# A change to a kernel

A Trainium2 kernel in raw Bass. Each change is traced through the code before it is run; then its result is given, and at the end why.

## The inputs

From the reference program:

~~~python
kernel_name = 'mk_hybrid_d1_jaxref_r8_982b76'
~~~

The reference program's inputs, by name, type and shape:

~~~text
L0_attn_a_x: float32 [4, 512, 128]
L0_attn_a_Wq: float32 [128, 128]
L0_attn_a_bq: float32 [128]
L0_attn_a_Wk: float32 [128, 128]
L0_attn_a_bk: float32 [128]
L0_attn_a_Wv: float32 [128, 128]
L0_attn_a_bv: float32 [128]
L0_attn_a_Wo: float32 [128, 128]
L0_attn_a_bo: float32 [128]
L0_attn_b_norm_g: float32 [128]
L0_attn_b_norm_b: float32 [128]
L0_attn_b_Wconcept: float32 [128, 128]
L0_attn_b_bconcept: float32 [128]
L0_attn_b_Wcg: float32 [128, 128]
L0_attn_b_bcg: float32 [128]
L0_attn_b_Wfg: float32 [64, 128]
L0_attn_b_bfg: float32 [64]
L0_attn_b_Wtg: float32 [1, 128]
L0_attn_b_btg: float32 [1]
L0_attn_b_Wband: float32 [4, 128]
L0_attn_b_bband: float32 [4]
L0_attn_b_Wsp: float32 [128, 128]
L0_attn_b_freq_importance: float32 [64]
L0_attn_b_log_decay: float32 [64]
L0_attn_b_frequencies: float32 [64]
L0_attn_b_dt: float32 [64]
L0_attn_b_Wgate: float32 [128, 128]
L0_attn_b_bgate: float32 [128]
L0_attn_b_Wfs: float32 [128, 128]
L0_attn_b_output_scale: float32 [1]
L0_attn_b_norm2_g: float32 [128]
L0_attn_b_norm2_b: float32 [128]
L0_attn_b_W1: float32 [512, 128]
L0_attn_b_b1: float32 [512]
L0_attn_b_W2: float32 [128, 512]
L0_attn_b_b2: float32 [128]
L0_ffn_W1: float32 [8, 512, 128]
L0_ffn_W2: float32 [8, 128, 512]
L0_ffn_Wr: float32 [8, 128]
~~~

## The kernel

This version passes the check below. Parts that the changes do not touch are left out, as marked.

~~~python
import math
from contextlib import ExitStack
import concourse.bass as bass
import numpy as np
from concourse import mybir
ALU = mybir.AluOpType
ACT = mybir.ActivationFunctionType
AX = mybir.AxisListType
F32 = mybir.dt.float32
BF16 = mybir.dt.bfloat16
I32 = mybir.dt.int32
U32 = mybir.dt.uint32
P = 128
B, S, D = 4, 512, 128
NT = B * S // P
TPB = S // P
EPS = 1e-5
ROUND = 12582912.0
NE, DFF = 8, 512
FT = DFF // P
NSLOT = (2 * NT * P + NE * (P - 1)) // P
GT = TPB
NG = NT // GT
# ... lines 24 to 26 left out
FIRST = (0, full_tiles(NG - 2), full_tiles(NG - 1), NSLOT)
STAGES = len(STAGE_GROUPS)
REGION = B * S + P
MW_PIECES = 4
ROW = D + 1
class Carver:
    def __init__(self, whole):
        self.whole, self.at = whole, 0
# ... lines 35 to 45 left out
    def __init__(self, engine, semaphore, base=0):
        self.engine, self.semaphore, self.count, self.base = engine, semaphore, 0, base
# ... lines 48 to 53 left out
    def link(self, instruction):
        self.did(instruction)
        self.settle()
# ... lines 57 to 61 left out
    def sem(name):
        made.append(nc.alloc_semaphore(f"{tag}_{name}"))
        return made[-1]
# ... lines 65 to 74 left out
def over_slot_tiles(engine, step, steps=NSLOT + 3, begin=0):
# ... lines 76 to 82 left out
class Router:
    def __init__(self, nc, ctx, c, mw, pads, xs_dram, s_weights):
        def sb(name, shape, dt=F32):
            return ctx.enter_context(nc.sbuf_tensor(f"r_{name}", shape, dt))
# ... lines 87 to 91 left out
        self.rows = sb("rows", [P, 2, NT, ROW])
        self.xnT = sb("xnT", [P, GT * P])
        self.lg = sb("lg", [P, NT, NE])
# ... lines 95 to 100 left out
        self.before = sb("before", [P, NT + 1, NE], BF16)
        self.pos = sb("pos", [P, NT, NE])
        self.mine = sb("mine", [P, NT, 2, NE])
        self.slot = sb("slot", [P, NT, 2])
# ... lines 105 to 121 left out
    def begin(self, sem, x, bank_t, bank_r, bank_n):
        self.x, self.bank_t = x, bank_t
        self.logit_sums = lambda g: bank_r(g)[:, 0:GT * NE]
# ... lines 125 to 129 left out
        self.s_number = sem("row_numbers")
        self.s_xn = sem("router_rows")
# ... lines 132 to 138 stand in the diff
        self.s_gap = sem("gap")
        self.s_egap = sem("exp_gap")
        self.s_gate = sem("expert_gates")
        self.s_slot = sem("slots")
# ... lines 143 to 152 left out
    def moments(self, dve, g, tiles=range(GT)):
        ch = self.chain
# ... lines 155 to 161 left out
    def rescale(self, dve, g, tiles=range(GT)):
        dve.wait_ge(self.s_rstd, g + 1)
        for t in tiles:
            n = g * GT + t
            dve.tensor_scalar(self.rows[:, 0, n, 0:D], self.x[:, n, :], self.mv[:, n, 0:1], self.rstd[:, n:n + 1],
                              ALU.subtract, ALU.mult).then_inc(self.s_xn, 1)
    def normalize(self, dve, g):
        self.rescale(dve, g)
    def highest(self, dve, g, src, k):
        ch, ts = self.chain, slice(g * GT, (g + 1) * GT)
# ... lines 172 to 175 left out
    def first_of(self, dve, g, k):
        ch, ts = self.chain, slice(g * GT, (g + 1) * GT)
        work, first = self.work[:, ts, :], self.first[:, ts]
        ch.link(dve.tensor_reduce(first, work, AX.X, ALU.max))
        ch.link(dve.tensor_tensor(self.oh[:, k, ts, :], work, bc(first, NE, 2), ALU.is_equal))
    def choice(self, dve, g, part):
        ch, ts = self.chain, slice(g * GT, (g + 1) * GT)
# ... lines 183 to 190 stand in the diff
            ch.link(dve.scalar_tensor_tensor(self.rest[:, ts, :], self.oh[:, 0, ts, :], -3e38, self.lg[:, ts, :],
                                             ALU.mult, ALU.add))
# ... lines 193 to 195 left out
        else:
            ch.link(dve.tensor_tensor(self.chosen[:, ts, :], self.oh[:, 0, ts, :], self.oh[:, 1, ts, :], ALU.add))
            for t in range(g * GT, (g + 1) * GT):
                m = dve.tensor_tensor(self.before[:, t + 1, :], self.before[:, t, :], self.chosen[:, t, :], ALU.add)
# ... lines 200 to 205 stand in the diff
    def second_choice(self, dve, g):
# ... lines 207 to 212 stand in the diff
        ch, ts = self.chain, slice(g * GT, (g + 1) * GT)
        dve.wait_ge(self.s_rank, g + 1)
        ch.link(dve.tensor_tensor(self.pos[:, ts, :], self.rank_sums(g).rearrange("p (t e) -> p t e", e=NE),
                                  bc(self.c["region"][:, :], GT, 1), ALU.add))
        for k in range(2):
            ch.did(dve.tensor_tensor(self.mine[:, ts, k, :], self.oh[:, k, ts, :], self.pos[:, ts, :], ALU.mult))
        ch.settle()
        ch.link(dve.tensor_reduce(self.slot[:, ts, :], self.mine[:, ts, :, :], AX.X, ALU.add))
        dve.tensor_copy(self.sloti[:, ts, :], self.slot[:, ts, :]).then_inc(self.s_slot, 1)
    def plan(self, dve, s):
        ch, c, tiles, taken = self.chain, self.c, self.tiles, self.taken
        at, last = slice(FIRST[s], FIRST[s + 1]), s == STAGES - 1
# ... lines 225 to 255 left out
        ch, gap, gate = self.chain, self.gap, self.gate
# ... lines 257 to 262 left out
    def inverse_root(self, pool, g):
        ts = slice(g * GT, (g + 1) * GT)
        pool.wait_ge(self.s_mv, (g + 1) * GT)
        pool.tensor_scalar(self.std[:, ts], self.mv[:, ts, 1], EPS, None, ALU.add).then_inc(self.s_var, 1)
        pool.wait_ge(self.s_var, g + 1)
        pool.tensor_tensor(self.rstd[:, ts], self.std[:, ts], self.c["minus_half"][:, 0, :], ALU.pow).then_inc(self.s_rstd, 1)
    def copies(self, act, g):
        self.copy_T(act, g)
        self.copy_rows(act, g)
    def copy_T(self, act, g):
        act.wait_ge(self.s_t, g + 1)
# ... lines 274 to 279 stand in the diff
                       ACT.Copy).then_inc(self.s_copy, 1)
    def gap_exponentials(self, act):
        act.wait_ge(self.s_gap, 1)
        act.activation(self.egap[:, :], self.gap[:, :], ACT.Exp).then_inc(self.s_egap, 1)
    def transposes(self, pe, g):
        pe.wait_ge(self.s_xn, GT * g + GT)
        if g:
            pe.wait_ge(self.s_tc, g)
        for t in range(GT):
            mm = pe.transpose(self.bank_t(g)[:, t * P:(t + 1) * P], self.rows[:, 0, GT * g + t, 0:D],
                              self.c["ident"][:, :])
        mm.then_inc(self.s_t, 1)
    def logits(self, pe, g):
        pe.wait_ge(self.s_weights, 16)
        pe.wait_ge(self.s_tc, g + 1)
        if g:
            pe.wait_ge(self.s_slot, g)
        for t in range(GT):
            mm = pe.matmul(self.logit_sums(g)[:, t * NE:(t + 1) * NE], self.xnT[:, t * P:(t + 1) * P],
                           self.mw["wr"][:, :], start=True, stop=True)
        mm.then_inc(self.s_lg, 1)
    def ranks(self, pe, g):
        flat = lambda a: a.rearrange("p a b -> p (a b)")
        pe.wait_ge(self.s_ch, g + 1)
        pe.matmul(self.rank_sums(g), self.c["before_bf"][:, :], flat(self.chosen[:, g * GT:(g + 1) * GT, :]),
                  start=True, stop=False)
        pe.matmul(self.rank_sums(g), self.c["ones_bf"][:, :], flat(self.before[:, g * GT:(g + 1) * GT, :]),
                  start=False, stop=True).then_inc(self.s_rank, 1)
    def totals(self, pe, s):
        pe.wait_ge(self.s_slot, STAGE_GROUPS[s])
        if s:
            pe.wait_ge(self.s_off, 2 * s)
        pe.matmul(self.total_sums(s), self.c["ones_bf"][:, :], self.before[:, STAGE_GROUPS[s] * GT, :], start=True,
                  stop=True).then_inc(self.s_total, 1)
# ... lines 314 to 321 left out
    def rows_written(self, sp, s, pads=NE):
# ... lines 323 to 330 left out
    def scatter(self, pool, g, k, tiles=range(GT)):
        pool.wait_ge(self.s_slot, g + 1)
        if k:
            pool.wait_ge(self.s_copy, g + 1)
        else:
            pool.wait_ge(self.s_xn, (g + 1) * GT)
        for t in tiles:
            n = g * GT + t
            pool.indirect_dma_start(self.xs_dram[:, :], bass.IndirectOffsetOnAxis(self.sloti[:, n, k:k + 1], 0),
                                    self.rows[:, k, n, :], None).then_inc(self.s_scat, 16)
# ... lines 341 to 344 left out
        self.ps, self.x, self.c, self.mw, self.router = ps, x, c, mw, router
# ... lines 346 to 486 left out
def last_experts(nc, experts, out):
    with ExitStack() as ctx:
        sem = phase_semaphores(nc, ctx, "moe1")
# ... lines 490 to 494 left out
        def _(dve):
# ... lines 496 to 498 left out
        def _(act):
# ... lines 500 to 503 left out
        def _(pe):
            over_slot_tiles(pe, lambda i, u: experts.tensor(pe, i, u))
        @block.sync
        def _(sp):
# ... lines 508 to 511 left out
        def _(pool):
            over_slot_tiles(pool, lambda i, u: experts.results(pool, i, u), NSLOT + 4)
            experts.add_first(pool)
NH, DH = 16, 8
HG = 4
UNITS = B * NH // HG
GROUPS = NH // HG
MROW = 9 * DH
KROWS = MROW + 2
SLOTS = 7
FREED = slice(2, 6)
MASKED = -1e30
WIDTH = [S - P * k for k in range(TPB)]
def attention(nc, ps, x, x_rows, c, consts, att, parts_dram, router, turns, experts, store, load_moe_weights, load_ssm_weights):
    with ExitStack() as ctx:
        def sb(name, shape, dt=F32):
            return ctx.enter_context(nc.sbuf_tensor(f"at_{name}", shape, dt))
        sem = phase_semaphores(nc, ctx, "at")
        w = {k: sb(f"w_{k}", list(v.shape)) for k, v in att.items()}
        hats = sb("hats", [P, 2, SLOTS, HG, S], BF16)
        hatq, hatk = hats[:, 0, :, :, :], hats[:, 1, :, :, :]
        vall = sb("vall", [P, NT, D])
        pt = store[:, 0:20 * S].rearrange("p (a k n) -> p a k n", a=2, k=5)
        vext = sb("vext", [P, TPB, NH, 32])
        mx = sb("mx", [P, 2, TPB, HG])
# ... lines 537 to 541 left out
        on = sb("on", [P, TPB, D])
# ... lines 543 to 562 left out
        s_mv, s_std, s_xn, s_t, s_xc = sem("moments"), sem("std"), sem("xn"), sem("xnT_psum"), sem("xnT_copied")
        s_pr, s_rot, s_v = sem("projected"), sem("rotated"), sem("values")
        s_full, s_p0, s_r1, s_p1, s_p2 = (sem(f"split{k}") for k in range(5))
        s_store = [sem(f"parts_stored{b}") for b in range(B)]
        s_hat = [sem(f"hat{i}") for i in range(SLOTS)]
        s_a, s_ar, s_b, s_e = sem("a_psum"), sem("a_max"), sem("b_psum"), sem("b_exp")
        s_pv, s_oc, s_vx, s_fill = sem("pv"), sem("o_copied"), sem("values_placed"), sem("fill")
# ... lines 570 to 580 stand in the diff
        idle = Carver(router.rows[:, :, :, :].rearrange("p k t o -> p (k t o)"))
        angle_temp = idle.take(4 * (TPB + 1) * NF)
        bias_temp = [idle.take(TOK)[0:3, :] for k in range(2)]
        early, late_q, late_k = Carver(vall[:, :, :].rearrange("p t d -> p (t d)")), \
            Carver(hatq[:, FREED, :, :].bitcast(F32).rearrange("p s h t -> p (s h t)")), \
            Carver(hatk[:, FREED, :, :].bitcast(F32).rearrange("p s h t -> p (s h t)"))
        home = {"w1": late_q, "hT": late_q, "ytok": late_k}
# ... lines 588 to 619 stand in the diff
                pe.wait_ge(s_xn, TPB * (b + 1))
                if b >= 2:
                    pe.wait_ge(s_xc, b - 1)
                for t in range(TPB):
                    mm = pe.transpose(ps[:, b % 2, t * P:(t + 1) * P], xn[:, b % 2, t, :], c["ident"][:, :])
                mm.then_inc(s_t, 1)
            def project(b):
                pe.wait_ge(s_xc, b + 1)
                for m in range(4):
                    if b:
                        pe.wait_ge(s_rot, 4 * (b - 1) + m + 1)
# ... lines 631 to 634 left out
                for t in range(TPB):
                    mm = pe.matmul(ps[:, 6 + b % 2, t * P:(t + 1) * P], xnT[:, b % 2, t * P:(t + 1) * P],
# ... lines 637 to 647 stand in the diff
                    mm = pe.matmul(bankA(n)[:, col + t * P:col + (t + 1) * P], c["ident_bf"][:, :],
# ... lines 649 to 666 stand in the diff
                        pe.wait_ge(s_oc, u)
                    if g == 0:
                        pe.wait_ge(s_vx, b + 1)
                for h in range(HG):
                    chunk, col = PLACE[h, t]
                    mm = pe.matmul(bankO[32 * h:32 * h + 32, t * P:S], vext[:, t, HG * g + h, :],
                                   pt[:, u % 2, chunk, col:col + WIDTH[t]],
                                   start=(t == 0), stop=(t == TPB - 1), skip_group_check=True)
                if t == TPB - 1:
                    mm.then_inc(s_pv, 1)
# ... lines 677 to 703 stand in the diff
                    pe.wait_ge(s_tc, 6 * b + r - 1)
                if r == 5 and b == 0:
                    pe.wait_ge(s_wo, 32)
                for t in range(TPB):
                    to = dst[:, t * P:(t + 1) * P]
                    if r < 4:
                        mm = pe.transpose(to, oT(GROUPS * b + t)[:, r * P:(r + 1) * P], c["ident"][:, :])
                    elif r == 4:
                        mm = pe.transpose(to, on[:, t, :], c["ident"][:, :])
# ... lines 713 to 724 stand in the diff
            transposed(0)
# ... lines 726 to 729 left out
                project(b)
# ... lines 731 to 785 stand in the diff
            expert(10)
            router.totals(pe, 2)
            over_slot_tiles(pe, lambda i, u: experts.tensor(pe, i, u), begin=11)
        @block.vector
        def _(dve):
            ch = Chain(dve, s_chain)
            def moments(b):
# ... lines 793 to 798 left out
            def normalize(b):
                ts = slice(b * TPB, (b + 1) * TPB)
                dve.wait_ge(s_std, b + 1)
                ch.link(dve.reciprocal(rstd[:, ts], std[:, ts]))
                if b >= 2:
                    dve.wait_ge(s_t, b - 1)
                for t in range(TPB):
                    n = b * TPB + t
                    dve.tensor_scalar(xn[:, b % 2, t, :], x[:, n, :], mv[:, n, 0:1], rstd[:, n:n + 1],
                                      ALU.subtract, ALU.mult).then_inc(s_xn, 1)
            def rotate(b):
                for m in range(4):
# ... lines 811 to 813 left out
                    dve.scalar_tensor_tensor(rot[:, m // 2, m % 2, :], ps[:, 2 + m, :], w["qk_bias"][:, m:m + 1],
                                             w["rotary"][:, m, :], ALU.add, ALU.mult).then_inc(s_rot, 1)
# ... lines 816 to 828 left out
            def constants_bf():
# ... lines 830 to 832 left out
                dve.tensor_copy(c["before_bf"][:, :], c["before"][:, :]).then_inc(s_bf, 1)
# ... lines 834 to 855 stand in the diff
                dve.wait_ge(s_mh, 2 * u + 1)
                dve.scalar_tensor_tensor(mh[:, :, 1, :], mx[:, u % 2, :, :], -1.0, mh[:, :, 0, :],
                                         ALU.mult, ALU.subtract).then_inc(s_mh, 1)
            def tail(b, r):
                bank = tail_bank(b, r)
                dve.wait_ge(s_tt, 6 * b + r + 1)
                if r < 4:
                    o = bank.rearrange("p (h c) -> p h c", c=32)
                    if b or r:
                        dve.wait_ge(s_tc, 6 * b + r)
                    if r == 0 and b:
                        dve.wait_ge(s_add, b)
                    dve.reciprocal(rden[:, :], o[:, :, DH]).then_inc(s_rd, 1)
                    dve.wait_ge(s_rd, 4 * b + r + 1)
                    dve.tensor_tensor(on[:, r, :].rearrange("p (h d) -> p h d", d=DH), o[:, :, 0:DH],
                                      bc(rden[:, :], DH, 2), ALU.mult).then_inc(s_tc, 1)
                elif r == 4:
                    dve.tensor_copy(onT[:, :], bank).then_inc(s_tc, 1)
                else:
                    dve.wait_ge(s_bo, b + 1)
                    xb = x[:, b * TPB:(b + 1) * TPB, :]
                    dve.tensor_tensor(xb, bank.rearrange("p (t d) -> p t d", d=D), xb, ALU.add).then_inc(s_tc, 1)
# ... lines 878 to 887 stand in the diff
            moments(1)
            normalize(1)
# ... lines 890 to 905 left out
            values(3)
# ... lines 907 to 957 stand in the diff
            experts.add_second(dve)
        @block.scalar
        def _(act):
# ... lines 961 to 967 left out
            def copy_xnT(b):
# ... lines 969 to 971 left out
                act.activation(xnT[:, b % 2, :], ps[:, b % 2, :], ACT.Copy).then_inc(s_xc, 1)
            def first_parts(b):
                if b >= 2:
                    act.wait_ge(s_store[b - 2], 32)
                for k in range(2):
                    act.wait_ge(s_full, 2 * b + k + 1)
                    act.activation(part[:, b % 2, k, 0, :], full[:, b % 2, k, :], ACT.Copy).then_inc(s_p0, 1)
# ... lines 979 to 992 left out
            def place_values(b):
                if b:
                    act.wait_ge(s_pv, GROUPS * b)
                else:
                    act.wait_ge(s_fill, 2)
                    act.wait_ge(s_v, B)
                src = vall[:, b * TPB:(b + 1) * TPB, :].rearrange("p t (h d) -> p (t h) d", d=DH)
                act.activation(vext[:, :, :, 0:DH].rearrange("p t h d -> p (t h) d"), src, ACT.Copy).then_inc(s_vx, 1)
            def tail(b, r):
                act.wait_ge(s_tt, 6 * b + r + 1)
                if r == 4:
                    act.activation(onT[:, :], tail_bank(b, r), ACT.Copy).then_inc(s_tc, 1)
                else:
                    act.activation(on[:, :, :].rearrange("p t d -> p (t d)"), tail_bank(b, r), ACT.Copy).then_inc(s_tc, 1)
            def o_copy(u):
                b, g = u // GROUPS, u % GROUPS
                act.wait_ge(s_pv, u + 1)
                if u >= 5:
                    act.wait_ge(s_tt, 6 * ((u - 5) // GROUPS) + 4)
                act.activation(oT(u)[:, :], bankO, ACT.Copy).then_inc(s_oc, 1)
# ... lines 1013 to 1030 left out
            turns.dt_gate(act)
            for b in (2, 3):
                act.wait_ge(s_store[b], 32)
# ... lines 1034 to 1071 stand in the diff
            act.wait_ge(router.s_gate, 1)
            experts.scale_first(act)
        @block.gpsimd
        def _(pool):
            def sums(b):
                for k in range(2):
                    pool.wait_ge(s_rot, 4 * b + 2 * k + 2)
# ... lines 1079 to 1100 left out
            for b in range(B):
                xb = x[:, b * TPB:(b + 1) * TPB, :]
# ... lines 1103 to 1113 stand in the diff
                    else:
# ... lines 1115 to 1125 stand in the diff
                    pool.wait_ge(turns.s_made, 1)
# ... lines 1127 to 1132 stand in the diff
            router.scatter(pool, 2, 0, range(0, 2))
            expert(5)
            router.scatter(pool, 2, 0, range(2, 4))
            router.inverse_root(pool, 3)
# ... lines 1137 to 1152 left out
        def _(sp):
            def load_x(b):
                ts = slice(b * TPB, (b + 1) * TPB)
                sp.dma_start(x[:, ts, :], x_rows[:, ts, :]).then_inc(s_x[b], 16)
            def load_hats(u):
                b, g, slot = u // GROUPS, u % GROUPS, u % SLOTS
                of = lambda k, p: parts_dram[b, k, p].rearrange("(d h) t -> d h t", h=NH)[:, HG * g:HG * (g + 1), :]
                for i in range(3):
                    rows = slice(3 * i * DH, 3 * (i + 1) * DH)
# ... lines 1162 to 1180 left out
            sp.dma_start(hatk[MROW:KROWS, :, :, :].rearrange("p s h t -> p (s h) t"),
                         bc(c["one_rows"][:, :], SLOTS * HG, 1)).then_inc(s_ones, 16)
            for u in range(SLOTS):
                if u % GROUPS == 0:
                    sp.wait_ge(s_store[u // GROUPS], 32)
                load_hats(u)
            max_row(0)
            for u in range(UNITS):
                if u + 1 < UNITS:
                    max_row(u + 1)
# ... lines 1191 to 1197 stand in the diff
                if u == 2:
                    router.spare_tiles(sp)
# ... lines 1200 to 1204 left out
            for i in range(FIRST[1]):
                if i == 4:
                    sp.wait_ge(s_pv, UNITS)
# ... lines 1208 to 1223 left out
NQ = 4
# ... lines 1225 to 1229 left out
class Moments:
# ... lines 1231 to 1237 left out
    def moments(self, dve, src, g):
# ... lines 1239 to 1243 left out
    def inverse_root(self, pool, minus_half, g):
        ts = slice(g * TPB, (g + 1) * TPB)
        pool.wait_ge(self.s_mv, (g + 1) * TPB)
        pool.tensor_scalar(self.std[:, ts], self.mv[:, ts, 1], EPS, None, ALU.add).then_inc(self.s_std, 1)
        pool.wait_ge(self.s_std, g + 1)
        pool.tensor_tensor(self.rstd[:, ts], self.std[:, ts], minus_half, ALU.pow).then_inc(self.s_rstd, 1)
    def normalize(self, dve, dst, src, g):
        dve.wait_ge(self.s_rstd, g + 1)
        for t in range(g * TPB, (g + 1) * TPB):
            dve.tensor_scalar(dst[:, t, :], src[:, t, :], self.mv[:, t, 0:1], self.rstd[:, t:t + 1],
                              ALU.subtract, ALU.mult).then_inc(self.s_done, 1)
class Turns:
    EARLY = ("dt_row", "freq_row", "steps", "bias_rows", "fi_row", "fi_col", "log_decay")
    def __init__(self, nc, ctx, c, dram):
        def sb(name, shape, dt=F32):
            return ctx.enter_context(nc.sbuf_tensor(f"tu_{name}", shape, dt))
# ... lines 1260 to 1263 left out
        self.col = sb("col", [P, 10])
# ... lines 1265 to 1270 left out
        self.s_made = sem("turns_made")
# ... lines 1272 to 1278 left out
    def angles(self, pool, part, temp, rows3):
        if part == 0:
            self.on_pool = Chain(pool, self.s_chain)
        ch = self.on_pool
# ... lines 1283 to 1287 left out
        def halves(a, hi, lo):
# ... lines 1289 to 1338 left out
    def vector_setup(self, dve):
        col, w = self.col, self.w
# ... lines 1341 to 1349 left out
    def scalar_setup(self, act):
        col, w = self.col, self.w
# ... lines 1352 to 1357 left out
def ssm(nc, ps, x, c, w, weights_loaded, tables_loaded, router, turns):
    with ExitStack() as ctx:
        def sb(name, shape, dt=F32):
            return ctx.enter_context(nc.sbuf_tensor(f"sm_{name}", shape, dt))
        sem = phase_semaphores(nc, ctx, "sm")
# ... lines 1363 to 1390 left out
        trig, col = turns.trig, turns.col
# ... lines 1392 to 1399 left out
        s_ch = sem("dve_chain")
        s_mv, s_std, s_rstd, s_xh = sem("moments"), sem("std"), sem("rstd"), sem("xh")
# ... lines 1402 to 1416 left out
        bankB, bankW = ps[:, 6, :], ps[:, 7, :]
# ... lines 1418 to 1430 left out
        def _(dve):
            ch = Chain(dve, s_ch)
            def moments(b):
# ... lines 1434 to 1438 left out
            def normalize(b):
                dve.wait_ge(s_rstd, b + 1)
                if b >= 2:
                    dve.wait_ge(s_t, b - 1)
                for t in range(TPB):
                    n = b * TPB + t
                    dve.tensor_scalar(xh[:, b % 2, t, :], x[:, n, :], mv[:, n, 0:1], rstd[:, 1, n:n + 1],
                                      ALU.subtract, ALU.mult).then_inc(s_xh, 1)
# ... lines 1447 to 1505 left out
            def multiply(q):
# ... lines 1507 to 1513 left out
                last = twice(kx) if q == NQ - 1 else kre
# ... lines 1515 to 1586 left out
            def add(b):
                dve.wait_ge(s_o, b + 1)
                dve.wait_ge(s_xs, b + 1)
                xb = x[:, tiles(b), :]
# ... lines 1591 to 1952 left out
    rows = lambda a: np.ascontiguousarray(np.broadcast_to(np.asarray(a, f).reshape(1, -1), (P, np.size(a))))
# ... lines 1954 to 1963 left out
    rows = np.zeros((2 * NE * P, ROW), np.float32)
# ... lines 1965 to 2018 left out
    col = lambda a: np.ascontiguousarray(a.reshape(-1, 1))
    rows = lambda a: np.ascontiguousarray(np.broadcast_to(a.reshape(1, -1), (P, a.size)))
# ... lines 2021 to 2049 left out
    rows = lambda a: np.ascontiguousarray(np.broadcast_to(a[None, :], (P, P)))
# ... lines 2051 to 2069 left out
def whole(nc, x_dram, out_dram, pads, consts, att, ssm_w, moe_w):
    whole_of = lambda t: t[tuple([slice(None)] * len(t.shape))]
    with ExitStack() as ctx:
        ps = ctx.enter_context(nc.psum_tensor("ps", [P, 8, S], F32))
# ... lines 2074 to 2083 left out
        router = Router(nc, ctx, c, mw, pads, xs, s_wr)
# ... lines 2085 to 2093 left out
        turns = Turns(nc, ctx, c, ssm_w)
        store = ctx.enter_context(nc.sbuf_tensor("store", [P, 20 * S], F32))
# ... lines 2096 to 2131 left out
~~~

## The check

Each version is built for the chip and then run in the instruction-level simulator with its race detector on. The run must end, and the outputs must be finite and agree with the reference within bounds. A version can fail by a data race, a semaphore race, a deadlock, NaN or inf, wrong values, a read of memory that it has not written, or a refusal by the build. The simulator fills memory that was never written with NaN and refuses most reads of bytes that still belong to an earlier tile.

## Change 1, to the kernel above

~~~diff
--- before.py
+++ after.py
@@ -132,7 +132,7 @@
         self.s_copy = sem("second_rows")
         self.s_t = sem("router_T_psum")
         self.s_tc = sem("router_T_copied")
-        self.s_lg = sem("logits")
+        self.s_lg, self.s_lgc = sem("logits"), sem("logits_copied")
         self.s_ch = sem("chosen")
         self.s_rank = sem("ranks")
         self.s_total = sem("totals")
@@ -183,8 +183,7 @@
         if part == 0:
             if g:
                 dve.wait_ge(self.s_ch, g)
-            dve.wait_ge(self.s_lg, g + 1)
-            ch.link(dve.tensor_copy(self.lg[:, ts, :], self.logit_sums(g).rearrange("p (t e) -> p t e", e=NE)))
+            dve.wait_ge(self.s_lgc, g + 1)
             self.highest(dve, g, self.lg, 0)
         elif part == 1:
             self.first_of(dve, g, 0)
@@ -200,6 +199,10 @@
                 if t + 1 < (g + 1) * GT:
                     ch.link(m)
             m.then_inc(self.s_ch, 1)
+    def read_logits(self, dve, g):
+        dve.wait_ge(self.s_lg, g + 1)
+        dve.tensor_copy(self.lg[:, g * GT:(g + 1) * GT, :],
+                        self.logit_sums(g).rearrange("p (t e) -> p t e", e=NE)).then_inc(self.s_lgc, 1)
     def first_choice(self, dve, g):
         self.choice(dve, g, 0)
         self.choice(dve, g, 1)
@@ -207,6 +210,7 @@
         self.choice(dve, g, 2)
         self.choice(dve, g, 3)
     def choose(self, dve, g):
+        self.read_logits(dve, g)
         self.first_choice(dve, g)
         self.second_choice(dve, g)
     def slots(self, dve, g):
@@ -274,6 +278,10 @@
         if g:
             act.wait_ge(self.s_lg, g)
         act.activation(self.xnT[:, :], self.bank_t(g), ACT.Copy).then_inc(self.s_tc, 1)
+    def copy_logits(self, act, g):
+        act.wait_ge(self.s_lg, g + 1)
+        act.activation(self.lg[:, g * GT:(g + 1) * GT, :].rearrange("p t e -> p (t e)"), self.logit_sums(g),
+                       ACT.Copy).then_inc(self.s_lgc, 1)
     def copy_rows(self, act, g):
         act.wait_ge(self.s_xn, (g + 1) * GT)
         act.activation(self.rows[:, 1, g * GT:(g + 1) * GT, 0:D], self.rows[:, 0, g * GT:(g + 1) * GT, 0:D],
@@ -570,11 +578,11 @@
         s_mh, s_mt, s_mc, s_md = sem("max_negated"), sem("maxT_psum"), sem("maxT_copied"), sem("max_rows")
         s_tt, s_tc, s_rd = sem("tail_psum"), sem("tail_read"), sem("denominator")
         s_causal, s_bo, s_add = sem("causal"), sem("bo_added"), sem("attention_added")
-        bankA = lambda k: ps[:, k % 2, :]
-        chunkB = lambda k: ps[:, 2 + 2 * (k % 2):4 + 2 * (k % 2), :]
+        bankA = lambda k: ps[:, k % 3, :]
+        bankB = lambda k: ps[:, 3 + k % 3, :]
         bankO, bankM = ps[:, 6, :], ps[:, 7, :]
         tail_bank = lambda b, r: ps[:, 4 + r % 2, :] if b == B - 1 else bankM
-        router_bank = lambda g: bankM if g < NG - 2 else bankA(1)
+        router_bank = lambda g: bankM if g < NG - 2 else ps[:, 1, :]
         router.begin(sem, x, router_bank, router_bank, lambda s: router_bank(STAGE_GROUPS[s] - 1))
         turns.begin(sem)
         turns.later(sem)
@@ -588,32 +596,34 @@
         experts.begin(sem, {k: home.get(k, early).make(shape, dt) for k, (shape, dt) in Experts.SHAPES.items()}, staged=True)
         WQKV = ("wqk", "qk_bias", "wv", "rotary", "bv")
         block = ctx.enter_context(nc.Block())
-        A_CHUNKS = [[(h, 3, 0)] for h in range(4)] + [[(h, 2, 0), (h, 0, 384)] for h in range(4)] \
-            + [[(h, 1, 0), (h + 1, 1, 256)] for h in (0, 2)]
+        A_CHUNKS = [[(h, 3, 0)] for h in range(4)] + [[(h, 2, 0)] for h in range(4)] \
+            + [[(h, 1, 0), (h + 1, 1, 256)] for h in (0, 2)] + [[(h, 0, h * P) for h in range(4)]]
+        NA, NB_ = len(A_CHUNKS), 10
         B_CHUNKS = [[(h, 0, 0, 0), (h, 1, 1, 0), (h, 3, 1, 384)] for h in range(4)] \
             + [[(h, 2, h // 2, 256 * (h % 2)) for h in range(4)]]
         PLACE = {(h, k): (n, S * bank + col) for n, ch in enumerate(B_CHUNKS) for h, k, bank, col in ch}
         def tail_rounds_before(u):
-            b, g = (u - 1) // GROUPS, (u - 1) % GROUPS
-            return max(0, 6 * (b - 1) + (0, 0, 3, 6)[g])
-        TAIL = {(1, 2): 0, (1, 3): 1, (1, 4): 2, (2, 0): 3, (2, 1): 4, (2, 2): 5}
-        unit = lambda g, k, q: (GROUPS * (q + 1) + g, k)
-        ROUTE_DVE, ROUTE_PE, ROUTE_ACT, SCATTERS = {}, {}, {}, {}
+            b, r = u // GROUPS, 0
+            if b == 0:
+                return 0
+            return 6 * (b - 1) + sum((v, k) < (u, 2) for v, k in TAIL_AT[b - 1])
+        TAIL_AT = [[(5, 0), (5, 1), (5, 3), (5, 4), (6, 0), (6, 1)],
+                   [(9, 0), (9, 1), (9, 3), (9, 4), (10, 0), (10, 1)],
+                   [(13, 3), (13, 4), (14, 0), (14, 1), (14, 3), (14, 4)]]
+        TAIL = {at: (b, r) for b, rounds in enumerate(TAIL_AT) for r, at in enumerate(rounds)}
         halves = (range(0, 2), range(2, 4))
-        for q in range(B - 1):
-            ROUTE_DVE |= {unit(2, 4, q): [("moments", q, halves[0])], unit(3, 0, q): [("moments", q, halves[1])],
-                          unit(3, 2, q): [("rescale", q, halves[0])],
-                          unit(3, 3, q): [("rescale", q, halves[1])]}
-            ROUTE_PE |= {unit(3, 3, q): [("transposes", q)]}
-            ROUTE_ACT |= {unit(3, 4, q): [("copies", q)]}
-        for q in range(NG - 2):
-            ROUTE_DVE |= {unit(4, 2, q): [("choice", q, 0)], unit(4, 3, q): [("choice", q, 1)],
-                          unit(4, 4, q): [("choice", q, 2)], unit(5, 0, q): [("choice", q, 3)], unit(5, 1, q): [("slots", q)]}
-            ROUTE_PE |= {unit(4, 1, q): [("logits", q)], unit(5, 1, q): [("ranks", q)]}
-            SCATTERS |= {unit(5, 0, q)[0]: (q, 0), unit(6, 0, q)[0]: (q, 1)}
-        ROUTE_ACT[unit(3, 4, NG - 2)] = [("copy_T", NG - 2)]
-        ROUTE_PE[UNITS - 2, 3] = [("totals", 0)]
-        ROUTE_DVE[UNITS - 2, 3] = [("plan", 0)]
+        ROUTE_PE = {(8, 0): ("transposes", 0), (8, 3): ("logits", 0), (11, 3): ("ranks", 0),
+                    (12, 3): ("transposes", 1), (13, 0): ("logits", 1), (15, 1): ("ranks", 1), (15, 3): ("totals", 0)}
+        ROUTE_ACT = {(8, 1): ("copy_T", 0), (8, 2): ("copy_rows", 0), (8, 4): ("copy_logits", 0),
+                     (12, 4): ("copy_T", 1), (13, 0): ("copy_rows", 1), (13, 1): ("copy_logits", 1)}
+        ROUTE_DVE = {(6, 4): ("moments", 0, halves[0]), (7, 0): ("moments", 0, halves[1]),
+                     (10, 2): ("choice", 0, 0), (10, 3): ("choice", 0, 1), (11, 1): ("choice", 0, 2),
+                     (11, 2): ("choice", 0, 3), (12, 0): ("slots", 0),
+                     (10, 4): ("moments", 1, halves[0]), (11, 0): ("moments", 1, halves[1]),
+                     (13, 2): ("choice", 1, 0), (14, 2): ("choice", 1, 1), (14, 4): ("choice", 1, 2),
+                     (15, 0): ("choice", 1, 3), (15, 2): ("slots", 1),
+                     (15, 3): ("moments", 2, halves[0]), (15, 4): ("moments", 2, halves[1])}
+        SCATTERS = {12: (0, 0), 13: (0, 1)}
         @block.tensor
         def _(pe):
             def transposed(b):
@@ -637,11 +647,11 @@
                                    w["wv"][:, :], start=True, stop=True)
                 mm.then_inc(s_pr, 1)
             def a_chunk(u, k):
-                n, slot = 10 * u + k, u % SLOTS
+                n, slot = NA * u + k, u % SLOTS
                 if k == 0:
                     pe.wait_ge(s_hat[slot], 96 * (u // SLOTS + 1))
-                if n >= 2:
-                    pe.wait_ge(s_ar, n - 1)
+                if n >= 3:
+                    pe.wait_ge(s_ar, n - 2)
                 for h, t, col in A_CHUNKS[k]:
                     pe.matmul(bankA(n)[:, col:col + (t + 1) * P], hatq[0:MROW, slot, h, t * P:(t + 1) * P],
                               hatk[0:MROW, slot, h, 0:(t + 1) * P], start=True, stop=True)
@@ -649,18 +659,19 @@
                                    c["mask_q_bf"][:, :], start=False, stop=True, skip_group_check=True)
                 mm.then_inc(s_a, 1)
             def b_chunk(u, k):
-                n, slot = 5 * u + k, u % SLOTS
+                n, slot = NB_ * u + k, u % SLOTS
                 if k == 0:
                     pe.wait_ge(s_md, 16 * (u + 1))
-                if n >= 2:
-                    pe.wait_ge(s_e, n - 1)
-                for h, t, bank, col in B_CHUNKS[k]:
-                    mm = pe.matmul(chunkB(n)[:, bank, col:col + WIDTH[t]], hatk[0:KROWS, slot, h, t * P:(t + 1) * P],
-                                   hatq[0:KROWS, slot, h, t * P:S], start=True, stop=True)
+                if n >= 3:
+                    pe.wait_ge(s_e, n - 2)
+                for h, t, bank, col in B_CHUNKS[k // 2]:
+                    if bank == k % 2:
+                        mm = pe.matmul(bankB(n)[:, col:col + WIDTH[t]], hatk[0:KROWS, slot, h, t * P:(t + 1) * P],
+                                       hatq[0:KROWS, slot, h, t * P:S], start=True, stop=True)
                 mm.then_inc(s_b, 1)
             def pv(u, t):
                 b, g = u // GROUPS, u % GROUPS
-                pe.wait_ge(s_e, 5 * u + (4 if t < 2 else 5))
+                pe.wait_ge(s_e, NB_ * u + (8 if t < 2 else 10))
                 pe.wait_ge(s_causal, 4 * u + t + 1)
                 if t == 0:
                     if u:
@@ -677,27 +688,20 @@
             def max_rows(u):
                 pe.wait_ge(s_mh, 2 * (u + 1))
                 if u:
-                    pe.wait_ge(s_mc, u)
-                if u > GROUPS + 1 and tail_rounds_before(u):
-                    pe.wait_ge(s_tc, tail_rounds_before(u))
-                b, g = (u - 1) // GROUPS, (u - 1) % GROUPS
-                if b >= 2 and g == 0:
-                    pe.wait_ge(router.s_tc, b - 1)
-                if b >= 2 and g == 1:
-                    pe.wait_ge(router.s_ch, b - 1)
-                if b >= 2 and g == 2:
-                    pe.wait_ge(router.s_slot, b - 1)
+                    bank_m_read(("rows", u - 1))
                 out = bankM.bitcast(BF16)
                 for t in range(TPB):
                     mm = pe.transpose(out[0:2 * HG, t * P:(t + 1) * P],
                                       mh[:, t, :, :].rearrange("p i h -> p (i h)"), c["ident_bf"][:, :])
                 mm.then_inc(s_mt, 1)
+            def bank_m_read(use):
+                what, n = use
+                pe.wait_ge(*{"rows": (s_mc, n + 1), "tail": (s_tc, n + 1), "transposes": (router.s_tc, n + 1),
+                             "logits": (router.s_lgc, n + 1), "ranks": (router.s_slot, n + 1)}[what])
             def tail(b, r):
                 last, dst = b == B - 1, tail_bank(b, r)
                 if r == 0:
                     pe.wait_ge(s_oc, GROUPS * (b + 1))
-                if r in (0, 3) and not last:
-                    pe.wait_ge(s_mc, min(GROUPS * (b + 1) + 3 + r // 3, UNITS))
                 if (b or r) and (not last or r >= 4):
                     pe.wait_ge(s_tc, 6 * b + r)
                 elif r >= 2:
@@ -713,12 +717,7 @@
                     else:
                         mm = pe.matmul(to, onT[:, t * P:(t + 1) * P], w["wo"][:, :], start=True, stop=True)
                 mm.then_inc(s_tt, 1)
-            def route(u, what, group):
-                if group < NG - 2 and what in ("transposes", "logits", "ranks"):
-                    pe.wait_ge(s_mc, min(u + 2, UNITS))
-                if what == "totals":
-                    pe.wait_ge(s_mc, UNITS)
-                    pe.wait_ge(s_tc, 6 * (B - 1))
+            def route(what, group):
                 {"transposes": router.transposes, "logits": router.logits, "ranks": router.ranks,
                  "totals": router.totals}[what](pe, group)
             pe.wait_ge(s_ident, 16)
@@ -731,55 +730,61 @@
             pe.wait_ge(s_xc, B)
             pe.wait_ge(s_bf, 3)
             for u in range(2):
-                for k in range(10):
+                for k in range(NA):
                     a_chunk(u, k)
                     if (u, k) == (1, 1):
                         pe.wait_ge(s_v, B)
                         max_rows(0)
             pe.wait_ge(s_rot, 4 * B)
             pe.wait_ge(s_ones, 16)
+            used = ("rows", 0)
             for u in range(UNITS):
-                b, g = u // GROUPS, u % GROUPS
-                for k in range(5):
+                for j in range(NA):
+                    k = j // 2
                     if u + 2 < UNITS:
-                        a_chunk(u + 2, 2 * k)
-                    b_chunk(u, k)
-                    if u + 2 < UNITS:
-                        a_chunk(u + 2, 2 * k + 1)
-                    if u and k:
+                        a_chunk(u + 2, j)
+                    if j < NB_:
+                        b_chunk(u, j)
+                    if u and j in (2, 4, 6, 8):
                         pv(u - 1, k - 1)
-                    if k == 0 and u + 1 < UNITS:
+                    if j == 4 and u + 1 < UNITS:
+                        bank_m_read(used)
                         max_rows(u + 1)
-                    if b and (g, k) in TAIL:
-                        if (g, k) == (1, 2) and b >= 2:
-                            pe.wait_ge(router.s_slot, b - 1)
-                        tail(b - 1, TAIL[g, k])
-                    for what in ROUTE_PE.get((u, k), ()):
-                        route(u, *what)
+                        used = ("rows", u + 1)
+                    if j % 2 and (u, k) in TAIL:
+                        bank_m_read(used)
+                        b, r = TAIL[u, k]
+                        tail(b, r)
+                        used = ("tail", 6 * b + r)
+                    if j % 2 and (u, k) in ROUTE_PE:
+                        bank_m_read(used)
+                        used = ROUTE_PE[u, k]
+                        route(*used)
             def expert(i):
                 experts.tensor(pe, i, i % 4)
-            expert(0)
             for t in range(TPB):
                 pv(UNITS - 1, t)
-            router.logits(pe, 2)
-            expert(1)
             tail(B - 1, 0)
             tail(B - 1, 1)
-            expert(2)
+            router.transposes(pe, 2)
             tail(B - 1, 2)
             tail(B - 1, 3)
+            expert(0)
+            router.logits(pe, 2)
+            tail(B - 1, 4)
+            expert(1)
+            tail(B - 1, 5)
+            expert(2)
             expert(3)
-            tail(B - 1, 4)
+            router.ranks(pe, 2)
             expert(4)
-            router.ranks(pe, 2)
-            tail(B - 1, 5)
+            router.totals(pe, 1)
             expert(5)
-            router.totals(pe, 1)
-            expert(6)
             pe.wait_ge(router.s_off, 4)
             router.transposes(pe, 3)
+            expert(6)
+            router.logits(pe, 3)
             expert(7)
-            router.logits(pe, 3)
             expert(8)
             expert(9)
             router.ranks(pe, 3)
@@ -834,22 +839,20 @@
                 for k in ("ident", "mask_q"):
                     dve.tensor_copy(c[k + "_bf"][:, :], c[k][:, :]).then_inc(s_bf, 1)
             def a_max(u, k):
-                n = 10 * u + k
+                n = NA * u + k
                 dve.wait_ge(s_a, n + 1)
                 if k == 0 and u >= 2:
                     dve.wait_ge(s_mh, 2 * (u - 1))
                 chunk = A_CHUNKS[k]
-                if len(chunk) == 2 and chunk[0][1] == chunk[1][1]:
-                    h, t, _ = chunk[0]
-                    m = dve.tensor_reduce(mx[:, u % 2, t, h:h + 2], bankA(n).rearrange("p (h c) -> p h c", h=2),
-                                          AX.X, ALU.max)
+                h, t, _ = chunk[0]
+                if len(chunk) > 1:
+                    m = dve.tensor_reduce(mx[:, u % 2, t, h:h + len(chunk)],
+                                          bankA(n).rearrange("p (h c) -> p h c", h=len(chunk)), AX.X, ALU.max)
                 else:
-                    for h, t, col in chunk:
-                        m = dve.tensor_reduce(mx[:, u % 2, t, h:h + 1], bankA(n)[:, col:col + (t + 1) * P],
-                                              AX.X, ALU.max)
+                    m = dve.tensor_reduce(mx[:, u % 2, t, h:h + 1], bankA(n)[:, 0:(t + 1) * P], AX.X, ALU.max)
                 m.then_inc(s_ar, 1)
             def negate(u):
-                dve.wait_ge(s_ar, 10 * (u + 1))
+                dve.wait_ge(s_ar, NA * (u + 1))
                 if u:
                     dve.wait_ge(s_mt, u)
                 dve.tensor_scalar(mh[:, :, 0, :], mx[:, u % 2, :, :], -1.0, None, ALU.mult).then_inc(s_mh, 1)
@@ -878,10 +881,7 @@
             def route(what, group, *which):
                 if what == "moments":
                     dve.wait_ge(s_add, group + 1)
-                if (what, group) == ("rescale", 0):
-                    dve.wait_ge(turns.s_made, 1)
-                {"moments": router.moments, "rescale": router.rescale, "choice": router.choice,
-                 "slots": router.slots, "plan": router.plan}[what](dve, group, *which)
+                {"moments": router.moments, "choice": router.choice, "slots": router.slots}[what](dve, group, *which)
             dve.memset(c["eps"][:, :], EPS).then_inc(s_eps, 1)
             moments(0)
             normalize(0)
@@ -907,51 +907,53 @@
             rests(3)
             router.start(dve)
             for u in range(2):
-                for k in range(10):
+                for k in range(NA):
                     a_max(u, k)
                 negate(u)
             for u in range(UNITS):
-                b, g = u // GROUPS, u % GROUPS
-                for k in range(5):
+                for j in range(NA):
+                    at = (u, j // 2)
                     if u + 2 < UNITS:
-                        a_max(u + 2, 2 * k)
-                        a_max(u + 2, 2 * k + 1)
-                    if b and TAIL.get((g, k), 4) < 4:
-                        tail(b - 1, TAIL[g, k])
-                    for what in ROUTE_DVE.get((u, k), ()):
-                        route(*what)
+                        a_max(u + 2, j)
+                    if j % 2 and at in TAIL and TAIL[at][1] < 4:
+                        tail(*TAIL[at])
+                    if j % 2 and at in ROUTE_DVE:
+                        route(*ROUTE_DVE[at])
                 if u + 2 < UNITS:
                     negate(u + 2)
+            router.plan(dve, 0)
             def expert(i):
                 experts.vector(dve, i, i % 4)
-            expert(0)
-            expert(1)
+            router.normalize(dve, 2)
             tail(B - 1, 0)
             tail(B - 1, 1)
-            expert(2)
             tail(B - 1, 2)
             tail(B - 1, 3)
+            expert(0)
             router.first_choice(dve, 2)
-            expert(3)
+            tail(B - 1, 4)
+            expert(1)
             router.second_choice(dve, 2)
-            tail(B - 1, 4)
-            expert(4)
-            router.slots(dve, 2)
             tail(B - 1, 5)
+            expert(2)
             dve.wait_ge(s_tc, 6 * B)
             router.moments(dve, 3)
+            expert(3)
+            router.slots(dve, 2)
+            expert(4)
+            router.normalize(dve, 3)
+            router.plan(dve, 1)
             expert(5)
-            router.plan(dve, 1)
             expert(6)
-            router.normalize(dve, 3)
+            router.read_logits(dve, 3)
+            router.first_choice(dve, 3)
             expert(7)
-            router.first_choice(dve, 3)
+            router.second_choice(dve, 3)
             expert(8)
-            router.second_choice(dve, 3)
+            router.slots(dve, 3)
             expert(9)
-            router.slots(dve, 3)
+            router.plan(dve, 2)
             expert(10)
-            router.plan(dve, 2)
             over_slot_tiles(dve, lambda i, u: experts.vector(dve, i, u), begin=11)
             router.gates(dve)
             turns.vector_setup(dve)
@@ -1034,38 +1036,40 @@
             rows_copy(0)
             place_values(0)
             for u in range(UNITS):
-                b, g = u // GROUPS, u % GROUPS
-                for k in range(5):
-                    n = 5 * u + k
+                for j in range(NB_):
+                    n, at = NB_ * u + j, (u, j // 2)
                     act.wait_ge(s_b, n + 1)
-                    if k == 0 and u >= 2:
+                    if j == 0 and u >= 2:
                         act.wait_ge(s_pv, u - 1)
-                    act.activation(pt[:, u % 2, k, :], chunkB(n).rearrange("p a b -> p (a b)"), ACT.Exp).then_inc(s_e, 1)
-                    if k == 0 and u + 1 < UNITS:
+                    act.activation(pt[:, u % 2, j // 2, S * (j % 2):S * (j % 2 + 1)], bankB(n), ACT.Exp).then_inc(s_e, 1)
+                    if j == 5 and u + 1 < UNITS:
                         rows_copy(u + 1)
-                    if k == 4 and u:
-                        o_copy(u - 1)
-                        if b and g == 0:
-                            place_values(b)
-                    if b and TAIL.get((g, k), 0) >= 4:
-                        tail(b - 1, TAIL[g, k])
-                    for part_, group in ROUTE_ACT.get((u, k), ()):
-                        {"copies": router.copies, "copy_T": router.copy_T}[part_](act, group)
+                    if j % 2 and at in TAIL and TAIL[at][1] >= 4:
+                        tail(*TAIL[at])
+                    if j % 2 and at in ROUTE_ACT:
+                        what, group = ROUTE_ACT[at]
+                        {"copy_T": router.copy_T, "copy_rows": router.copy_rows, "copy_logits": router.copy_logits}[what](act, group)
+                if u:
+                    o_copy(u - 1)
+                    if u % GROUPS == 0:
+                        place_values(u // GROUPS)
             def expert(i):
                 experts.scalar(act, i, i % 4)
+            o_copy(UNITS - 1)
+            router.copy_T(act, 2)
             expert(0)
-            o_copy(UNITS - 1)
+            router.copy_logits(act, 2)
             expert(1)
+            router.copy_rows(act, 2)
             expert(2)
-            router.copy_rows(act, 2)
             expert(3)
             expert(4)
             expert(5)
+            router.copy_T(act, 3)
             expert(6)
-            router.copy_T(act, 3)
+            router.copy_rows(act, 3)
             expert(7)
             expert(8)
-            router.copy_rows(act, 3)
             over_slot_tiles(act, lambda i, u: experts.scalar(act, i, u), begin=9)
             router.gap_exponentials(act)
             turns.scalar_setup(act)
@@ -1103,11 +1107,18 @@
                 pool.tensor_tensor(xb, xb, bc(w["bo"][:, :], TPB, 1), ALU.add).then_inc(s_bo, 1)
             pool.wait_ge(s_const, 16 * (len(consts) - 1))
             pool.wait_ge(s_half, 1)
+            def add_attention(b):
+                xb = x[:, b * TPB:(b + 1) * TPB, :]
+                pool.wait_ge(s_tc, 6 * (b + 1))
+                pool.tensor_tensor(xb, xb, on[:, :, :], ALU.add).then_inc(s_add, 1)
             for u in range(UNITS):
-                if u % GROUPS == 3 and u // GROUPS:
+                if u in (6, 10, 15):
+                    add_attention(u // GROUPS - 1)
+                if u in (7, 11):
                     router.inverse_root(pool, u // GROUPS - 1)
+                    router.rescale(pool, u // GROUPS - 1)
                 for t in range(TPB):
-                    pool.wait_ge(s_e, 5 * u + (4 if t < 2 else 5))
+                    pool.wait_ge(s_e, NB_ * u + (8 if t < 2 else 10))
                     chunk, col = PLACE[0, t]
                     if t == 2:
                         own = pt[:, u % 2, chunk, :].rearrange("p (h q) -> p h q", h=HG)[:, :, 0:P]
@@ -1115,11 +1126,6 @@
                         own = pt[:, u % 2, 0:HG, col:col + P]
                     pool.affine_select(out=own, in_=own, compare_op=ALU.is_ge, fill=0.0, base=0,
                                        pattern=[[0, HG], [1, P]], channel_multiplier=-1).then_inc(s_causal, 1)
-                if u // GROUPS and u % GROUPS == 1:
-                    b = u // GROUPS - 1
-                    xb = x[:, b * TPB:(b + 1) * TPB, :]
-                    pool.wait_ge(s_tc, 6 * (b + 1))
-                    pool.tensor_tensor(xb, xb, on[:, :, :], ALU.add).then_inc(s_add, 1)
                 if u < turns.PARTS:
                     turns.angles(pool, u, angle_temp, bias_temp)
                 if u == turns.PARTS:
@@ -1127,6 +1133,9 @@
                     router.numbers(pool)
                 if u in SCATTERS:
                     router.scatter(pool, *SCATTERS[u])
+            router.scatter(pool, 1, 0)
+            router.inverse_root(pool, 2)
+            router.scatter(pool, 1, 1)
             def expert(i):
                 experts.results(pool, i, i % 4)
             expert(4)
@@ -1191,7 +1200,7 @@
                 if u and u + SLOTS - 1 < UNITS:
                     n = u + SLOTS - 1
                     sp.wait_ge(s_store[n // GROUPS], 32)
-                    sp.wait_ge(s_b, 5 * u)
+                    sp.wait_ge(s_b, NB_ * u)
                     load_hats(n)
                 if 0 <= u - 6 < 2 * MW_PIECES:
                     load_moe_weights(sp, u - 6)
~~~

### Trace

1. Hunks in order.
 - Router: new semaphore `s_lgc`; the logits copy leaves `choice` for `read_logits` (DVE) or `copy_logits` (ACT).
 - Banks: `bankA` becomes banks 0-2, `bankB` single banks 3-5, and the late router bank is `ps[:, 1, :]`.
 - Tables: `A_CHUNKS` has 4+4+2+1 = 11 entries, `NB_` is 10, and `TAIL`, `ROUTE_*` and `SCATTERS` are keyed by unit.
 - PE: `bank_m_read(used)` replaces the fixed bankM waits; the closing order changes.
 - DVE and ACT: the loops run by `j`, and router work moves.
 - Pool: it takes `rescale` for groups 0 and 1, and `add_attention` moves to u = 6, 10, 15.
 - SP: `s_b` is scaled to `NB_ * u`.

2. A chunks. Chunk 10 holds four 128-column blocks; the mask goes to `col + t * P`, in range. `a_max` splits 512 by `h=4` into `mx[:, u % 2, 0, 0:4]`. A single t=2 chunk reads only 0:384, which is what was written. Reuse: n=3 takes bank 0 and waits `s_ar` 1, so chunk 0 was read; n=175 takes bank 1 and waits 173, covering chunk 172. `negate` waits 11(u+1). Counts close.

3. B chunks. For k//2 < 4, bank 0 holds 512 columns and bank 1 holds 384+128. For chunk 4 each bank holds 256+256. Every bank is filled before Exp. ACT writes `pt[..., S*(j%2)...]`, matching `PLACE`'s `S * bank + col`. `pv` waits 10u+8 or 10u+10, as does Pool. SP at u loads unit u+6 after `s_b >= 10u`, so unit u-1 in that slot is finished.

4. Is the first use of bank 2 by an A chunk ordered after `rotate(3)`? `project` fills the banks that `rotate` reads as `ps[:, 2 + m, :]`, so m=0 is bank 2. `a_chunk(0, 2)` has n=2 and no `s_ar` wait, and `pe.wait_ge(s_rot, 4 * B)` comes only after the prelude. Earlier PE waits are `s_xc`, `s_bf` 3 and `s_hat[0]` 96. `project(3)` itself waits only for `rotate(2)`. If the part stores are issued on SP ahead of `load_hats(0)`, SP has already waited for batch 3's parts, which derive from `rotate(3)`, and `s_hat[0]` then carries the order. The lines that issue the stores, and the place of `constants_bf()` on DVE, are left out. This stays open; the Trainium skill's PSUM page makes a bank overlap by two engines an error, so if it is unordered it is a race.

5. BankM, units 4 to 6. `max_rows(5)` runs at u=4, j=4; ACT's `rows_copy(5)` follows at j=5. `tail(0,0)` at (5,0) waits `s_mc` 6 and `s_oc` 4, the latter from the end of ACT unit 4. `tail(0,1)` waits `s_tc` 1 from DVE at (5,0). `max_rows(6)` waits `s_tc` 2. Rounds 4 and 5 at (6,0) and (6,1) are read by ACT at those places, and `max_rows(7)` waits `s_tc` 6. No cycle.

6. Units 8 to 15. `transposes(0)` at (8,0) waits `s_mc` 9; `max_rows(9)` waits `router.s_tc` 1 from ACT at (8,1). Logits at (8,3) are copied at (8,4), and `tail(1,0)` waits `s_lgc` 1. `ranks(0)` at (11,3) waits `s_ch` 1 from DVE (11,2); `max_rows(13)` waits `s_slot` 1 from DVE (12,0). `transposes(1)` at (12,3) is copied at (12,4), `logits(1)` at (13,0) is copied at (13,1). `ranks(1)` at (15,1) waits `s_tc` 18 and `s_ch` 2. `totals` at (15,3) waits `s_slot` 2. "totals" is missing from the `bank_m_read` dict, but nothing follows it in the loop, so no lookup fails.

7. `oT` reuse. `o_copy(9)` waits `s_tt` 10, given at (9,4), and runs at the end of ACT unit 10. `o_copy(13)` waits 16, given at (14,1), and runs at the end of unit 14. Both precede in PE order.

8. Pool. `add_attention(0)` at u=6 waits `s_tc` 6, reached by (6,1), while PE needs unit 6's causal work only in unit 7. DVE moments at (6,4) and (7,0) wait `s_add` 1; Pool's `inverse_root(0)` at u=7 waits `s_mv` 4. `rescale` then reads `rstd` behind `s_rstd`, all in SBUF, so GpSimd may do it. The old `s_made` wait before group 0 is gone: `angle_temp` lies in `router.rows`. Pool itself waits `s_made` at u == `turns.PARTS`, before u=7 if `PARTS` is at most 6. Its value is left out.

9. Mixed increments. `s_lgc` gets 1-3 from ACT and 4 from DVE after DVE waited for 3. `s_xn` gets 1-8 from Pool and the rest from DVE, after `choice(1, 0)` waited `s_lgc` 2, which follows `transposes(1)` and its wait for 8. No wait can be met by a different increment.

10. The end, group 2. Bank 1 last held n=175, read by DVE before `normalize(2)` raises `s_xn`; `transposes(2)` waits 12. Tails for b=3 use banks 4 and 5, and `pv(15, t)` has waited `s_e` 160. `first_choice(2)` waits ACT's copy after expert(0), and PE's `logits(2)` follows its expert(0). Rounds 4 and 5 alternate through `s_tc`. No cycle.

11. Group 3. DVE `normalize(3)` now precedes DVE expert(5), yet it needs Pool's `inverse_root(3)`, behind Pool expert(5). Pool starts at 4 and runs `NSLOT + 4` steps against `NSLOT + 3`, so results(5) appears to serve tile 1, finished at step 4, which DVE has issued. `slots(3)` follows DVE expert(8) while PE puts `ranks(3)` after expert(9); `plan(2)` follows DVE expert(9) while PE reaches totals after expert(10). That closes only if `tensor(i)` needs no more than `vector(i - 1)`. The staged pipeline suggests so, but its body is left out.

12. Weighing. Printed counts, banks and shapes agree throughout. The riskiest new access is `a_chunk(0, 2)` in bank 2, which the `s_hat[0]` wait closes if the stores precede it on SP. Next is PE one expert step ahead of DVE, then the `PARTS` value. None of these is shown to fail, so the forecast is a pass with a real chance of a race on bank 2.

Verdict before the run: it passes the check (chance of passing: 60 in 100).

### Result

The version failed with a data race.

~~~text
PsumBankConflict: PSUM bank conflict (core 0): DVE READ(ps) and the earlier PE WRITE(ps) both use PSUM bank 2, partitions 0-31, and nothing orders them: the earlier instruction is PE instruction #54 and engine DVE is only synchronized with PE instructions through #41.
Prior Instruction I-134 :  PE Matmult out=[dt.float32@ps_set+1408:[[4096, 128], [1, 128]]] in=[dt.bfloat16@c_mask_q_bf_set:[[128, 128], [1, 128]], dt.bfloat16@c_ident_bf_set:[[128, 128], [1, 128]]] start_tensor_calc=False stop_tensor_calc=True tile_size=(128, 128) tile_position=(0, 0)  update:S[at_a_psum]++1
Current Instruction I-3631 : DVE TensorScalarPtr wait:S[at_split0]>=5 out=[dt.float32@store_set+2048:[[10240, 128], [1, 512]]] in=[dt.float32@ps_set+1024:[[4096, 128], [1, 512]], dt.float32@at_w_qk_bias_set:[[4, 128], [1, 1]], dt.float32@at_w_rotary_set:[[2048, 128], [1, 512]]] op0=AluOpType.add reverse0=False op1=AluOpType.mult reverse1=False apply_transpose=False is_tensor_scalar_addr=False is_scalar_tensor_tensor=True is_tensor_tensor_scan=False negate_second_output=False  update:S[at_rotated]++1
~~~

## Trying a fix

Step 4 found it. PE #54 is the mask matmul of `a_chunk(0, 2)` at column 384 of bank 2; DVE's I-3631 is `rotate(3)` with m=0. `s_hat[0]` does not order them, so `s_rot` must be awaited before the prelude; DVE runs `a_max` later anyway.

~~~diff
--- before.py
+++ after.py
@@ -730,4 +730,5 @@
             pe.wait_ge(s_xc, B)
             pe.wait_ge(s_bf, 3)
+            pe.wait_ge(s_rot, 4 * B)
             for u in range(2):
                 for k in range(NA):
@@ -736,5 +737,4 @@
                         pe.wait_ge(s_v, B)
                         max_rows(0)
-            pe.wait_ge(s_rot, 4 * B)
             pe.wait_ge(s_ones, 16)
             used = ("rows", 0)
~~~

`s_rot` reaches 16 only after DVE has read banks 2 to 5 for the last batch, so every A and B chunk now follows those reads. No cycle arises: `project(3)` is already issued, and `a_chunk(0, 3)` had to wait for `a_max` behind `rotate(3)` in any case. The remaining risks were hidden by this fault: Pool's `rescale` over `angle_temp`, and the closing order of the experts, whose bodies are left out. Chance of passing: 72 in 100.

The patched version passed the check.

The run confirms the order on `s_rot` and shows no second fault; the patched version was not run on a chip. The patch cures the fault but orders more than needed. "Before the prelude" is too early: a count of 13 before `a_chunk(0, 2)` would do, so chunks 0 and 1 give up their overlap with the last `rotate` reads. That the read is `rotate(3)` follows from the waits: `project(3)` already waits for `rotate(2)` to read bank 2, so only the last batch's read is left unordered before `a_chunk(0, 2)`.

## Why change 1 failed

The rule comes from the message and the Trainium skill's PSUM page: two engines may not use one bank in the same quadrant of 32 partitions unless something orders them. `if n >= 3` exempts n=2. Before the change A used banks 0 and 1, and B chunks reached banks 2 to 5 only after `pe.wait_ge(s_rot, 4 * B)`. If a chip lets the accesses meet, it gives an error and wrong data; a `start=True` write before the read destroys the projection.

The trace in hindsight. Step 4 found the right pair but left it open on "`s_hat[0]` then carries the order". Step 12 then turned the open question into a pass.

The assumption was that SP had waited for batch 3's parts before loading unit 0. The message shows that no such order held, and the printed loop does not supply it: `if u % GROUPS == 0:` followed by `sp.wait_ge(s_store[u // GROUPS], 32)`. For u=0 this is `s_store[0]`, batch 0 only. Batch 3's `s_store[3]` is waited for with unit 12, loaded at u=6. Lines that might have supplied the order otherwise, such as those that issue the stores, are left out.

The counts of steps 2, 3, 5, 6 and 7 recount correctly. The doubts of steps 8 and 11 lie in lines that the patch leaves alone, and the patched version passed with them.

To carry over. When a change enlarges a rotation of PSUM banks, find the previous phase's last reader of each bank added and the wait that precedes its first write. The first trips skip the rotation's own reuse wait, so they need an order of their own.
